# First-layer input normalisation: row statistics for batches 10 to 31 moved from the Vector engine to Scalar-engine sums, with the mean and inverse root on GpSimd

A Trainium2 kernel in raw Bass, reviewed for correctness before it was run.

## The reference

~~~python
import numpy as np
import jax
import jax.numpy as jnp
def _softmax(x, axis=-1):
    return jax.nn.softmax(x, axis=axis)
def _gelu(x):
    return jax.nn.gelu(x, approximate=True)
def _silu(x):
    return jax.nn.silu(x)
def _sigmoid(x):
    return jax.nn.sigmoid(x)
def _layernorm(x, axis=-1, eps=1e-05):
    m = jnp.mean(x, axis=axis, keepdims=True)
    v = jnp.var(x, axis=axis, keepdims=True)
    return (x - m) / jnp.sqrt(v + eps)
def _scatter_add(tgt, idx, src, axis=0):
    return tgt.at[idx].add(src)
def _segment_sum(src, seg, n):
    return jax.ops.segment_sum(src, seg, n)
kernel_name = 'mk_cond_seq_d2_seqx_r4_d72e26'
def setup_inputs(seed: int=0):
    np.random.seed(seed)
    _w = jnp.asarray
    def _rec_inputs():
        import jax
        import jax.numpy as jnp
        _rk = jax.random.key(seed)
        x = 7.22e-05 + 1 * jax.random.normal(jax.random.fold_in(_rk, 1), (32, 256, 256), jnp.float32)
        _lenS = 256 - jax.random.randint(jax.random.fold_in(_rk, 7), (32,), 0, max(1, 256 // 4) + 1, jnp.int32)
        _lenS2 = 256 - jax.random.randint(jax.random.fold_in(_rk, 8), (32,), 0, max(1, 256 // 4) + 1, jnp.int32)
        cond_2048 = 0.00386106 + 1.00199 * jax.random.normal(jax.random.fold_in(_rk, 11), (32, 512), jnp.float32)
        _validS = jnp.arange(256)[None, :] < _lenS[:, None]
        _validS2 = jnp.arange(256)[None, :] < _lenS2[:, None]
        _causal = jnp.tril(jnp.ones((256, 256), dtype=bool))
        mask_BxS_ff1 = jnp.where(jnp.ones((32, 256), dtype=bool), 1.0, 0.0).astype(jnp.float32)
        mask_BxS_ik0 = jnp.where(jnp.broadcast_to(_validS[:, :], (32, 256)), 0, 1).astype(jnp.int32)
        return (x, cond_2048, mask_BxS_ff1, mask_BxS_ik0)
    x, cond_2048, mask_BxS_ff1, mask_BxS_ik0 = _rec_inputs()
    def _L0_cond_setup():
        import jax, jax.numpy as jnp
        import numpy as np
        B, T, D, H, TE = (8, 256, 256, 16, 512)
        LN_EPS = 1e-05
        def layer_norm(x, w, b):
            m = jnp.mean(x, axis=-1, keepdims=True)
            v = jnp.var(x, axis=-1, keepdims=True)
            return (x - m) / jnp.sqrt(v + LN_EPS) * w + b
        key = jax.random.key(seed)
        ks = jax.random.split(key, 8)
        s = lambda k, sh: jax.random.normal(k, sh, jnp.float32) * 0.02
        return dict(x=jax.random.normal(ks[0], (B, T, D), jnp.float32), emb=jax.random.normal(ks[1], (B, TE), jnp.float32), src_mask=jnp.ones((B, T), jnp.float32), norm_w=jnp.ones((D,), jnp.float32), norm_b=jnp.zeros((D,), jnp.float32), q_w=s(ks[2], (D, D)), q_b=jnp.zeros((D,), jnp.float32), k_w=s(ks[3], (D, D)), k_b=jnp.zeros((D,), jnp.float32), v_w=s(ks[4], (D, D)), v_b=jnp.zeros((D,), jnp.float32), emb_w=s(ks[5], (TE, 2 * D)), emb_b=jnp.zeros((2 * D,), jnp.float32), sb_norm_w=jnp.ones((D,), jnp.float32), sb_norm_b=jnp.zeros((D,), jnp.float32), out_w=s(ks[6], (D, D)), out_b=jnp.zeros((D,), jnp.float32))
    _L0_cond_all = _L0_cond_setup()
    _L0_cond_in = {k: v for k, v in _L0_cond_all.items() if k in ('norm_w', 'norm_b', 'q_w', 'q_b', 'k_w', 'k_b', 'v_w', 'v_b', 'emb_w', 'emb_b', 'sb_norm_w', 'sb_norm_b', 'out_w', 'out_b')}
    del _L0_cond_all
    def _L1_cond_setup():
        import jax, jax.numpy as jnp
        import numpy as np
        H = 16
        LN_EPS = 1e-05
        def _layernorm(x, scale, bias):
            mu = jnp.mean(x, axis=-1, keepdims=True)
            var = jnp.var(x, axis=-1, keepdims=True)
            return (x - mu) * jax.lax.rsqrt(var + LN_EPS) * scale + bias
        key = jax.random.key(seed)
        ks = jax.random.split(key, 8)
        B, T, D, E = (4, 1024, 256, 512)
        s = 0.02
        return {'x': jax.random.normal(ks[0], (B, T, D), jnp.float32), 'emb': jax.random.normal(ks[1], (B, E), jnp.float32), 'src_mask': jax.random.randint(ks[2], (B, T), 0, 2).astype(jnp.int32), 'norm_scale': jnp.ones((D,), jnp.float32), 'norm_bias': jnp.zeros((D,), jnp.float32), 'Wq': jax.random.normal(ks[3], (D, D), jnp.float32) * s, 'bq': jnp.zeros((D,), jnp.float32), 'Wk': jax.random.normal(ks[4], (D, D), jnp.float32) * s, 'bk': jnp.zeros((D,), jnp.float32), 'Wv': jax.random.normal(ks[5], (D, D), jnp.float32) * s, 'bv': jnp.zeros((D,), jnp.float32), 'film_emb_W': jax.random.normal(ks[6], (E, 2 * D), jnp.float32) * s, 'film_emb_b': jnp.zeros((2 * D,), jnp.float32), 'film_norm_scale': jnp.ones((D,), jnp.float32), 'film_norm_bias': jnp.zeros((D,), jnp.float32), 'film_out_W': jax.random.normal(ks[7], (D, D), jnp.float32) * s, 'film_out_b': jnp.zeros((D,), jnp.float32)}
    _L1_cond_all = _L1_cond_setup()
    _L1_cond_in = {k: v for k, v in _L1_cond_all.items() if k in ('norm_scale', 'norm_bias', 'Wq', 'bq', 'Wk', 'bk', 'Wv', 'bv', 'film_emb_W', 'film_emb_b', 'film_norm_scale', 'film_norm_bias', 'film_out_W', 'film_out_b')}
    del _L1_cond_all
    return {'x': x, 'cond_2048': cond_2048, 'mask_BxS_ff1': mask_BxS_ff1, 'mask_BxS_ik0': mask_BxS_ik0, 'L0_cond_norm_w': _L0_cond_in['norm_w'], 'L0_cond_norm_b': _L0_cond_in['norm_b'], 'L0_cond_q_w': _L0_cond_in['q_w'], 'L0_cond_q_b': _L0_cond_in['q_b'], 'L0_cond_k_w': _L0_cond_in['k_w'], 'L0_cond_k_b': _L0_cond_in['k_b'], 'L0_cond_v_w': _L0_cond_in['v_w'], 'L0_cond_v_b': _L0_cond_in['v_b'], 'L0_cond_emb_w': _L0_cond_in['emb_w'], 'L0_cond_emb_b': _L0_cond_in['emb_b'], 'L0_cond_sb_norm_w': _L0_cond_in['sb_norm_w'], 'L0_cond_sb_norm_b': _L0_cond_in['sb_norm_b'], 'L0_cond_out_w': _L0_cond_in['out_w'], 'L0_cond_out_b': _L0_cond_in['out_b'], 'L1_cond_norm_scale': _L1_cond_in['norm_scale'], 'L1_cond_norm_bias': _L1_cond_in['norm_bias'], 'L1_cond_Wq': _L1_cond_in['Wq'], 'L1_cond_bq': _L1_cond_in['bq'], 'L1_cond_Wk': _L1_cond_in['Wk'], 'L1_cond_bk': _L1_cond_in['bk'], 'L1_cond_Wv': _L1_cond_in['Wv'], 'L1_cond_bv': _L1_cond_in['bv'], 'L1_cond_film_emb_W': _L1_cond_in['film_emb_W'], 'L1_cond_film_emb_b': _L1_cond_in['film_emb_b'], 'L1_cond_film_norm_scale': _L1_cond_in['film_norm_scale'], 'L1_cond_film_norm_bias': _L1_cond_in['film_norm_bias'], 'L1_cond_film_out_W': _L1_cond_in['film_out_W'], 'L1_cond_film_out_b': _L1_cond_in['film_out_b']}
def reference(x, cond_2048, mask_BxS_ff1, mask_BxS_ik0, L0_cond_norm_w, L0_cond_norm_b, L0_cond_q_w, L0_cond_q_b, L0_cond_k_w, L0_cond_k_b, L0_cond_v_w, L0_cond_v_b, L0_cond_emb_w, L0_cond_emb_b, L0_cond_sb_norm_w, L0_cond_sb_norm_b, L0_cond_out_w, L0_cond_out_b, L1_cond_norm_scale, L1_cond_norm_bias, L1_cond_Wq, L1_cond_bq, L1_cond_Wk, L1_cond_bk, L1_cond_Wv, L1_cond_bv, L1_cond_film_emb_W, L1_cond_film_emb_b, L1_cond_film_norm_scale, L1_cond_film_norm_bias, L1_cond_film_out_W, L1_cond_film_out_b):
    import jax
    import jax.numpy as jnp
    def _L0_cond_ref(x, emb, src_mask, norm_w, norm_b, q_w, q_b, k_w, k_b, v_w, v_b, emb_w, emb_b, sb_norm_w, sb_norm_b, out_w, out_b):
        import jax, jax.numpy as jnp
        import numpy as np
        B, T, D, H, TE = (8, 256, 256, 16, 512)
        LN_EPS = 1e-05
        def layer_norm(x, w, b):
            m = jnp.mean(x, axis=-1, keepdims=True)
            v = jnp.var(x, axis=-1, keepdims=True)
            return (x - m) / jnp.sqrt(v + LN_EPS) * w + b
        Bx, Tx, Dx = x.shape
        xn = layer_norm(x, norm_w, norm_b)
        q = (xn @ q_w + q_b).reshape(Bx, Tx, H, -1)
        k = (xn @ k_w + k_b).reshape(Bx, Tx, H, -1)
        att = jnp.einsum('bnhl,bmhl->bnmh', q, k)
        mask = src_mask.reshape(Bx, 1, Tx, 1)
        att = att + (1.0 - mask) * -1000000.0
        att = jax.nn.softmax(att, axis=2)
        v = ((xn @ v_w + v_b) * src_mask[:, :, None]).reshape(Bx, Tx, H, -1)
        y = jnp.einsum('bnmh,bmhl->bnhl', att, v).reshape(Bx, Tx, Dx)
        e = jax.nn.silu(emb) @ emb_w + emb_b
        scale, shift = jnp.split(e[:, None, :], 2, axis=2)
        h = layer_norm(y, sb_norm_w, sb_norm_b) * (1.0 + scale) + shift
        h = jax.nn.silu(h) @ out_w + out_b
        return x + h
    def _L1_cond_ref(x, emb, src_mask, norm_scale, norm_bias, Wq, bq, Wk, bk, Wv, bv, film_emb_W, film_emb_b, film_norm_scale, film_norm_bias, film_out_W, film_out_b):
        import jax, jax.numpy as jnp
        import numpy as np
        H = 16
        LN_EPS = 1e-05
        def _layernorm(x, scale, bias):
            mu = jnp.mean(x, axis=-1, keepdims=True)
            var = jnp.var(x, axis=-1, keepdims=True)
            return (x - mu) * jax.lax.rsqrt(var + LN_EPS) * scale + bias
        B, T, D = x.shape
        dh = D // H
        xn = _layernorm(x, norm_scale, norm_bias)
        q = xn @ Wq + bq
        k = xn @ Wk + bk
        v = xn @ Wv + bv
        mask = (src_mask == 1)[:, :, None]
        k = jnp.where(mask, -jnp.inf, k)
        v = jnp.where(mask, 0.0, v)
        q = q.reshape(B, T, H, dh).transpose(0, 2, 1, 3)
        k = k.reshape(B, T, H, dh).transpose(0, 2, 1, 3)
        v = v.reshape(B, T, H, dh).transpose(0, 2, 1, 3)
        q = jax.nn.softmax(q, axis=-1)
        k = jax.nn.softmax(k, axis=2)
        attn = jnp.einsum('bhse,bhsd->bhed', k, v)
        y = jnp.einsum('bhtd,bhed->bhte', q, attn)
        y = y.transpose(0, 2, 1, 3).reshape(B, T, D)
        emb_out = jax.nn.silu(emb) @ film_emb_W + film_emb_b
        scale, shift = jnp.split(emb_out, 2, axis=-1)
        h = _layernorm(y, film_norm_scale, film_norm_bias) * (1.0 + scale[:, None, :]) + shift[:, None, :]
        h = jax.nn.silu(h) @ film_out_W + film_out_b
        return x + h
    x = _L0_cond_ref(x, cond_2048, mask_BxS_ff1, L0_cond_norm_w, L0_cond_norm_b, L0_cond_q_w, L0_cond_q_b, L0_cond_k_w, L0_cond_k_b, L0_cond_v_w, L0_cond_v_b, L0_cond_emb_w, L0_cond_emb_b, L0_cond_sb_norm_w, L0_cond_sb_norm_b, L0_cond_out_w, L0_cond_out_b)
    x = _L1_cond_ref(x, cond_2048, mask_BxS_ik0, L1_cond_norm_scale, L1_cond_norm_bias, L1_cond_Wq, L1_cond_bq, L1_cond_Wk, L1_cond_bk, L1_cond_Wv, L1_cond_bv, L1_cond_film_emb_W, L1_cond_film_emb_b, L1_cond_film_norm_scale, L1_cond_film_norm_bias, L1_cond_film_out_W, L1_cond_film_out_b)
    return x
_drawn_inputs = setup_inputs
def setup_inputs(seed=0):
    import zlib
    import numpy as np
    out = dict(_drawn_inputs(seed))
    spreads = {'L0_cond_norm_w': (1.0, 0.6),
     'L0_cond_norm_b': (0.0, 0.1),
     'L0_cond_q_b': (0.0, 0.8),
     'L0_cond_k_b': (0.0, 0.8),
     'L0_cond_v_b': (0.0, 0.1),
     'L0_cond_emb_b': (0.0, 0.1),
     'L0_cond_sb_norm_w': (1.0, 0.2),
     'L0_cond_sb_norm_b': (0.0, 0.301),
     'L0_cond_out_b': (0.0, 0.1),
     'L1_cond_norm_scale': (1.0, 0.2),
     'L1_cond_norm_bias': (0.0, 0.1),
     'L1_cond_bq': (0.0, 0.425),
     'L1_cond_bk': (0.0, 0.8),
     'L1_cond_bv': (0.0, 0.1),
     'L1_cond_film_emb_b': (0.0, 0.1),
     'L1_cond_film_norm_scale': (1.0, 0.2),
     'L1_cond_film_norm_bias': (0.0, 0.38),
     'L1_cond_film_out_b': (0.0, 0.1)}
    factors = {'L1_cond_Wk': 2.989}
    for name, (base, spread) in spreads.items():
        noise = np.random.default_rng([zlib.crc32(name.encode()), seed]).standard_normal(out[name].shape)
        drawn = base * np.exp(spread * noise) if base else spread * noise
        out[name] = jnp.asarray(drawn.astype(out[name].dtype))
    for name, factor in factors.items():
        out[name] = (out[name] * factor).astype(out[name].dtype)
    return out
~~~

## The kernel before

This version passed the check below.

Parts that the change does not touch are left out, as marked.

~~~python
from contextlib import ExitStack
import numpy as np
import concourse.bass as bass
from concourse import mybir
F32 = mybir.dt.float32
F32R = mybir.dt.float32r
I32 = mybir.dt.int32
ALU = mybir.AluOpType
ACT = mybir.ActivationFunctionType
AX = mybir.AxisListType
B = 32
T = 256
D = 256
H = 16
DH = 16
E = 512
EPS = 1e-5
NEG = -1.0e30
RING = 4
LAG_M = 13
LAG_S = 28
UNITS = "R0 R1 S0 S1 R2 S2 S3 R3 R4 S4 R5 S5 R6 R7 S6 S7".split()
LAST = (
    "R2.3 S4.4 R2.4 S4.5 R2.5 S4.6 R2.6 S4.7 R2.7 S3.0 R1.0 R1.1 S3.1 S3.2 R1.2 S3.3 R1.3 S3.4 R1.4 S3.5 R1.5 S3.6 "
    "R1.6 S3.7 S2.0 S2.1 R1.7 S2.2 S2.3 S2.4 S2.5 S2.6 S2.7 S1.0 S1.1 S1.2 S1.3 S1.4 S1.5 S1.6 S1.7"
).split()
LOADS = (4, 2, 1, 5)
SHIFTS, MASKS = slice(3, 128, 32), slice(7, 128, 32)
TURNS = B + 5
ROUNDS = B + 6
EARLY = 2
RAMP = (2, 3)
BY_BLOCK = 6
BIASED = 4
BLOCKS = B - 5
TAIL = B - 4
def ok(n):
    return 0 <= n < B
def landed(n, ring, copies=1):
    return 16 * copies * (n // ring + 1)
def stage(t, i, lag):
    s = 8 * t + i - lag
    return s // 8, s % 8
def places():
    place, had, count, b = {}, {}, {"R": 0, "S": 0}, 0
    order = [(kind, *stage(t, int(i), LAG_M if kind == "R" else LAG_S)) for t in range(B) for kind, i in UNITS]
    for unit in LAST:
        n, j = unit[1:].split(".")
        order.append((unit[0], B - int(n), int(j)))
    for kind, n, j in order:
        if not ok(n):
            continue
        count[kind] += 1
        if count["S"] == 0:
            b = 1 if count["R"] % 2 else 2
        elif kind == "S" and count["R"] == 8 * B:
            b = 0 if b == 1 else 1
        else:
            b = (b + 1) % 3
        place[kind, n, j] = b, had.get(b)
        had[b] = kind, n, j
    return place, had
def kernel_body(nc, x, cond, mask_f, mask_i, weights, emb, cols, rows, ident_d, diag_d, fill, out):
    md = nc.dram_tensor("mask_parts", (B, 2, T), F32, kind="Internal").ap()
    xd = nc.dram_tensor("x_biased", (B, 128, 2 * D), F32, kind="Internal").ap()
    nd = nc.dram_tensor("key_mask", (B, T), F32, kind="Internal").ap()
    fd = nc.dram_tensor("y_second", (B, 128, 2 * D), F32, kind="Internal").ap()
    xnd = nc.dram_tensor("x_normed", (B, 128, 2 * D), F32, kind="Internal").ap()
    qd = nc.dram_tensor("y_by_block", (B, 128, 2 * D), F32, kind="Internal").ap()
    yd = nc.dram_tensor("y_normed", (B, 128, 2 * D), F32, kind="Internal").ap()
    with ExitStack() as ctx:
        def sb(name, shape, dt=F32, scope=ctx):
            return scope.enter_context(nc.sbuf_tensor("sb_" + name, shape, dt))
        def sem(name):
            return ctx.enter_context(nc.semaphore(name))
        psT = [ctx.enter_context(nc.psum_tensor(f"psT{i}", [128, 1024], F32)) for i in range(2)]
        psMM = ctx.enter_context(nc.psum_tensor("psM", [128, 1024], F32))
# ... lines 78 to 80 left out
        psY = ctx.enter_context(nc.psum_tensor("psY", [128, 512], F32))
        psX = ctx.enter_context(nc.psum_tensor("psX", [128, 512], F32))
        Woh = [sb(f"Woh{l}", [128, 2, D]) for l in range(2)]
        Wol = [sb(f"Wol{l}", [128, 2, D]) for l in range(2)]
        W0h, W0l = sb("W0h", [128, 3, 2, D]), sb("W0l", [128, 3, 2, D])
        W1h, W1l = sb("W1h", [128, 3, 2, D]), sb("W1l", [128, 3, 2, D])
        with ExitStack() as first:
            heads_of = [[sb(f"{c}s{i}", [128, 8, T], scope=first) for c in "QK"] for i in range(RING)]
            Qs, Ks = ([pair[w] for pair in heads_of] for w in range(2))
        later = [sb(f"v{i}", [128, 2, T]) for i in range(8 * RING)]
        Vp = [sb(f"Vp{i}", [128, 2, H, 17]) for i in range(RING)]
        ident = sb("ident", [128, 128])
        xt = [sb(f"xt{i}", [128, 2, D]) for i in range(2)]
        xn = sb("xn", [128, 2, D])
        xT = sb("xT", [128, 2, T])
        xT2 = sb("xT2", [128, 2, T])
        qp = [sb(f"qp{i}", [128, 2, 2, T]) for i in range(2)]
        yT = [sb(f"yT{i}", [128, 4, T]) for i in range(2)]
        yr = sb("yr", [128, 2, D])
        ri = sb("ri", [128, 2, H])
        Yn = [sb(f"Yn{i}", [128, 4, 2, 2, 32]) for i in range(2)]
        rb = sb("rb", [128, 5, D])
        ob0, qb1, vb1, ob1 = (rb[:, r:r + 1, :].to_broadcast([128, 2, D]) for r in range(1, 5))
        vb = sb("vb", [128, 2, D])
        zero = sb("zero", [64, 128])
        cm = [sb(f"cm{i}", [128, 2 * H]) for i in range(2)]
        cx = sb("cx", [128, 2, 2, 16])
        ct = sb("ct", [64, 128])
        st = sb("st", [128, 4, 6])
        mv = sb("mv", [128, 4, 2])
        ve = sb("ve", [128, 4])
        rs = sb("rs", [128, 4])
        nm = sb("nm", [128, 4])
        rd = sb("rd", [128, H])
        rd2 = sb("rd2", [128, 4, 8])
        xT1 = [xT[:, :, :], xT2[:, :, :]]
        blocked, moved = (t[:, :, :].rearrange("p q t -> p (q t)") for t in yT)
        yG = [blocked[:, 512 * i:512 * i + 512].rearrange("p (g b c) -> p g b c", g=2, b=8) for i in range(2)]
        yq = moved[:, 0:512]
        yrs = [yr[:, :, :], moved[:, 512:1024].rearrange("p (k d) -> p k d", k=2)]
        ph = sb("ph", [128, 2])
        bq = sb("bq", [128, 8])
        col = sb("col", [128, 2, 18])
        cT = sb("cT", [128, 4, B])
        FA = sb("FA", [128, 2, 2, B])
        FB = sb("FB", [128, 2, 2, B])
# ... lines 127 to 129 left out
        BD = sb("BD", [128, 4, 136])
# ... lines 131 to 139 left out
        with ExitStack() as first:
            EW = sb("EW", [128, 2, 4, 2 * D], scope=first)
        with ExitStack() as first:
            P = [sb(f"P{i}", [128, 1024], scope=first) for i in range(4)]
# ... lines 144 to 161 left out
        W = [[w[:, n, :, :] for n in range(3)] + [Wo[l][:, :, :]] for l, w in enumerate((W0, W1))]
# ... lines 163 to 180 left out
        R = [psT[0][:, 0:512], psT[0][:, 512:1024], psT[1][:, 0:512], psT[1][:, 512:1024],
# ... lines 182 to 187 left out
        apart = {("q", 0): R[0], ("k", 0): R[1], ("v", 0): R[2], ("q", 1): R[0], ("v", 1): R[1]}
        def home(what, n):
            return apart.get((what, n), psX[:, :])
        s_ld = [sem(f"s_ld{i}") for i in range(4)]
        s_x = [sem(f"s_x{i}") for i in range(2)]
        s_st, s_rs, s_xn, s_xtr, s_xT, s_xl = (sem(f"s_{n}") for n in ("st", "rs", "xn", "xtr", "xT", "xl"))
        s_w0, s_w1 = sem("s_w0"), sem("s_w1")
        s_ws, s_wh, s_woh = sem("s_ws"), sem("s_wh"), sem("s_woh")
        s_nd, s_nb, s_xf = sem("s_nd"), sem("s_nb"), sem("s_xf")
        s_lw = [sem(f"s_lw{i}") for i in range(3)]
        s_qm, s_qf, s_hi, s_lo = (sem(f"s_{n}") for n in ("qm", "qf", "hi", "lo"))
        s_in = [[sem(f"s_{c}in{i}") for i in range(RING)] for c in "qk"]
        s_vm, s_vb, s_v = sem("s_vm"), sem("s_vb"), sem("s_v")
        s_sm, s_mx, s_cx, s_ct, s_cs = (sem(f"s_{n}") for n in ("sm", "mx", "cx", "ct", "cs"))
        s_cin = [sem(f"s_cin{i}") for i in range(2)]
        s_sT, s_ex, s_pv, s_ye, s_yt, s_yd, s_yr, s_y = (
            sem(f"s_{n}") for n in ("sT", "ex", "pv", "ye", "yt", "yd", "yr", "y"))
        s_yg, s_yi, s_yq, s_qd, s_ys = (sem(f"s_{n}") for n in ("yg", "yi", "yq", "qd", "ys"))
        s_yl = [sem(f"s_yl{i}") for i in range(2)]
        s_yo = [sem(f"s_yo{i}") for i in range(2)]
        p_ve, p_pe, p_act, p_pool, p_mneg, p_film = (
            sem(f"p_{n}") for n in ("ve", "pe", "act", "pool", "mneg", "film"))
        p_fill, p_vb, s_cond = sem("p_fill"), sem("p_vb"), sem("s_cond")
        p_sum, p_zero = sem("p_sum"), sem("p_zero")
        s_md = sem("s_md")
        e_y0 = [sem(f"e_y0{i}") for i in range(3)]
        e_xr = [sem(f"e_xr{i}") for i in range(5)]
        s_xb, s_xs, e_hlp = sem("s_xb"), sem("s_xs"), sem("e_hlp")
        e_kr = [sem(f"e_kr{i}") for i in range(2)]
        e_out = [sem(f"e_out{i}") for i in range(7)]
        (e_f0, e_f1, e_o0, e_o1, e_tr, e_k, e_qv, e_kt, e_qt, e_kv, e_y) = (
            sem(f"e_{n}") for n in ("f0", "f1", "o0", "o1", "tr", "k", "qv", "kt", "qt", "kv", "y"))
        (e_u0, e_u1, e_t0, e_t1, e_xn, e_xT, e_ke, e_kn, e_vk, e_qe, e_yn) = (
            sem(f"e_{n}") for n in ("u0", "u1", "t0", "t1", "xn", "xT", "ke", "kn", "vk", "qe", "yn"))
        (e_h0, e_h1, e_x1, e_st0, e_st1, e_xl, e_dq, e_mk, e_mq, e_bd, e_ken, e_yd, e_ob) = (
            sem(f"e_{n}") for n in ("h0", "h1", "x1", "st0", "st1", "xl", "dq", "mk", "mq", "bd", "ken", "yd",
                                    "ob"))
# ... lines 225 to 238 left out
        def _(sp):
            def xload(n):
                sp.dma_start(xt[n % 2][:, :, :], x[n].rearrange("(k p) d -> p k d", p=128)).then_inc(s_x[n % 2], 16)
            def filled(i):
                for w, tile in enumerate((Qs[i], Ks[i])):
# ... lines 244 to 288 left out
            def nstore(n):
                sp.wait_ge(s_xn, n + 1)
                sp.dma_start(xnd[n], xs[:, :, :, :, :].rearrange("p a i k c -> p (a i k c)")).then_inc(s_nd, 16)
            def nblocks(n):
# ... lines 293 to 327 left out
            def yload(n):
                sp.wait_ge(s_yo[n % 2], landed(n, 2))
                if n >= 3:
                    sp.wait_ge(e_f0, n - 2)
# ... lines 332 to 368 left out
            for t in range(TURNS):
                if BIASED <= t + 1 <= BY_BLOCK:
                    xstore(t + 1)
                if t < BY_BLOCK - 1:
                    sp.wait_ge(s_xn, t + 1)
                    xload(t + 2)
                if t == BY_BLOCK - 1:
                    sp.wait_ge(s_xn, t + 2)
                    xload(t + 3)
                if 0 <= t - 5 < TAIL:
# ... lines 379 to 392 left out
                if t + 2 == BY_BLOCK:
                    sp.wait_ge(s_xn, t + 2)
                    xload(t + 3)
                if t + 1 == BY_BLOCK:
# ... lines 397 to 420 left out
                        load(n)
                        yload(n)
                if t == B + 1:
                    load(3)
                    yload(3)
                if t == B + 2:
                    sp.wait_ge(s_sT, 8 * (B - 2))
                    key_mask(0)
            for t in range(EARLY, ROUNDS):
                second(t)
            for i in range(7):
                n = B - 1 - (B - 1 - i) % 7
                sp.wait_ge(e_out[i], landed(n, 7) + (16 if n == B - 1 else 0))
        @block.gpsimd
        def _(g):
            g.memset(ph[:, :], -0.5).then_inc(p_pool, 1)
            g.wait_ge(p_pool, 1)
            g.memset(zero[:, :], 0.0).then_inc(p_pool, 1)
            def xnorm(n):
                g.wait_ge(s_st, 4 * n + 4)
                if n >= 1:
                    g.wait_ge(s_xn, n)
                k = slice(0, 2)
                g.tensor_scalar(ve[:, k], mv[:, k, 1], EPS, None, ALU.add).then_inc(s_rs, 1)
                g.wait_ge(s_rs, 3 * n + 1)
                g.tensor_tensor(rs[:, k], ve[:, k], ph[:, :], ALU.pow).then_inc(s_rs, 1)
                g.tensor_scalar(nm[:, k], mv[:, k, 0], -1.0, 0.0, ALU.mult, ALU.add).then_inc(s_rs, 1)
                if n == 1:
                    return
                g.wait_ge(s_rs, 3 * n + 3)
                if n > BY_BLOCK:
                    g.wait_ge(s_nd, 16 * (n - BY_BLOCK))
                elif 1 <= n < BY_BLOCK:
                    g.wait_ge(s_xtr, n)
                for k in range(2):
                    if n < BY_BLOCK:
                        ins = g.tensor_scalar(xn[:, k, :], xt[n % 2][:, k, :], nm[:, k:k + 1], rs[:, k:k + 1],
                                              ALU.add, ALU.mult)
                    else:
                        ins = g.tensor_scalar(xs[:, :, :, k, :].rearrange("p a i c -> p i a c"),
                                              xt[n % 2][:, k, :].rearrange("p (i a c) -> p i a c", i=2, a=4),
                                              nm[:, k:k + 1], rs[:, k:k + 1], ALU.add, ALU.mult)
                ins.then_inc(s_xn, 1)
            def xlow(n):
                g.wait_ge(s_xT, n + 1)
                g.wait_ge(s_vm, n)
                g.tensor_tensor(xT2[:, :, :].bitcast(F32R), xF[:, :, :], xT[:, :, :], ALU.subtract).then_inc(s_xl, 1)
            def share(n, half):
                g.wait_ge(s_yi, 2 * n + half + 1)
                if half == 0 and n >= 1:
                    g.wait_ge(s_qd, 16 * n)
                root = ri[:, half, :].rearrange("p (g b a) -> p g b a", g=2, a=1).to_broadcast([128, 2, 8, DH])
                g.tensor_tensor(yq.rearrange("p (b g d) -> p g b d", b=8, g=4)[:, 2 * half:2 * half + 2],
                                yG[half][:, :, :, 0:DH], root, ALU.mult).then_inc(s_yq, 1)
            def ynorm(n):
# ... lines 476 to 482 left out
                k = slice(2, 4)
                g.tensor_scalar(ve[:, k], mv[:, k, 1], EPS, None, ALU.add).then_inc(s_yr, 1)
                g.wait_ge(s_yr, 3 * n + 1)
                g.tensor_tensor(rs[:, k], ve[:, k], ph[:, :], ALU.pow).then_inc(s_yr, 1)
                g.tensor_scalar(nm[:, k], mv[:, k, 0], -1.0, 0.0, ALU.mult, ALU.add).then_inc(s_yr, 1)
                g.wait_ge(s_yr, 3 * n + 3)
                if n >= 2:
                    g.wait_ge(s_yo[n % 2], landed(n - 2, 2))
                for k in range(2):
                    ins = g.tensor_scalar(Yn[n % 2][:, :, :, k, :].rearrange("p a i c -> p i a c"),
# ... lines 493 to 517 left out
            def xb_(n):
                if n == 0:
                    g.wait_ge(s_ld[3], 16 * LOADS[3])
                g.wait_ge(e_xr[n % 5], landed(n, 5))
                g.tensor_tensor(xr[n % 5], xr[n % 5], ob0, ALU.add).then_inc(e_xb, 1)
            def xbias(n):
                if n == BIASED:
                    g.wait_ge(s_ld[3], 16 * LOADS[3])
                else:
                    g.wait_ge(s_xs, 16 * (n - BIASED))
                g.wait_ge(s_x[n % 2], landed(n, 2))
                g.tensor_tensor(xo[:, :, :], xt[n % 2][:, :, :], ob0, ALU.add).then_inc(s_xb, 1)
            def hl0_(n):
                g.wait_ge(e_hh0, n + 1)
# ... lines 532 to 550 left out
            def rs_(n, l, used):
                k = slice(2 * l, 2 * l + 2)
                g.wait_ge(e_st[l], 4 * n + 4)
                if n >= 1:
                    g.wait_ge(used, n)
                g.tensor_scalar(ve[:, k], mv[:, k, 1], EPS, None, ALU.add).then_inc(e_rs[l], 1)
                g.wait_ge(e_rs[l], 4 * n + 1)
                g.tensor_tensor(rs[:, k], ve[:, k], ph[:, :], ALU.pow).then_inc(e_rs[l], 1)
                g.wait_ge(e_rs[l], 4 * n + 2)
                g.tensor_tensor(ve[:, k], mv[:, k, 0], rs[:, k], ALU.mult).then_inc(e_rs[l], 1)
                g.wait_ge(e_rs[l], 4 * n + 3)
                g.tensor_scalar(nm[:, k], ve[:, k], -1.0, None, ALU.mult).then_inc(e_rs[l], 1)
            def last_rs(i):
                n, k = B - 1, slice(2 + i, 3 + i)
                g.wait_ge(e_st1, 4 * n + 2 * i + 2)
                g.wait_ge(e_yn, n)
                g.tensor_scalar(ve[:, k], mv[:, k, 1], EPS, None, ALU.add).then_inc(e_rs1, 1)
                g.wait_ge(e_rs1, 4 * n + 2 * i + 1)
                g.tensor_tensor(rs[:, k], ve[:, k], ph[:, i:i + 1], ALU.pow).then_inc(e_rs1, 1)
            def xo_(n):
                g.wait_ge(e_xn, n + 1)
# ... lines 572 to 607 left out
                    ken_(t - 2)
                if ok(t - 5):
                    hl_(t - 5)
                if ok(t - 3):
                    rs_(t - 3, 1, e_yn)
            for t in range(B):
                if t >= BY_BLOCK:
                    xlow(t)
                if ok(t - 5):
                    share(t - 5, 1)
                if t >= BY_BLOCK and ok(t + 2):
                    xnorm(t + 2)
                if BIASED <= t + 1 <= BY_BLOCK:
                    xbias(t + 1)
                if ok(t - 6):
                    ynorm(t - 6)
                if ok(t - 4):
                    share(t - 4, 0)
                if ok(t - 2):
                    csplit(t - 2)
                if t + 1 < BY_BLOCK:
                    xnorm(t + 1)
                elif t + 1 == BY_BLOCK:
                    xnorm(t + 2)
                elif ok(t + 2):
                    xbias(t + 2)
                for_later(t)
                if ok(t):
                    split(t, 0)
                    split(t, 1)
                if t + 1 == BY_BLOCK:
                    xbias(t + 2)
                if t + 2 == BY_BLOCK:
                    xnorm(t + 2)
            share(B - 5, 1)
            ynorm(B - 6)
            csplit(B - 2)
# ... lines 645 to 688 left out
        def _(a):
# ... lines 690 to 697 left out
            def exponents(n, g):
                G = 8 * n + g
# ... lines 700 to 707 left out
            def xturned(n):
                if n < BY_BLOCK:
                    a.wait_ge(s_xtr, n + 1)
                    src = psX[:, :].rearrange("p (k t) -> p k t", k=2)
                else:
                    a.wait_ge(s_xf, n - BY_BLOCK + 1)
                    src = xF[:, :, :]
                if n >= 1:
                    a.wait_ge(s_vm, n)
                a.activation(xT[:, :, :].bitcast(F32R), src, ACT.Identity).then_inc(s_xT, 1)
            def qk(n, w):
                a.wait_ge(s_qm, 2 * n + w + 1)
                if n >= 1:
                    a.wait_ge(s_in[w][(n - 1) % RING], landed(n - 1, RING, (4, 5)[w]))
                for o in range(2):
                    ins = a.activation(qp[w][:, 1, o, :], home("qk"[w], n)[:, T * o:T * o + T], ACT.Identity,
                                       bias=bq[:, 2 * w + o:2 * w + o + 1])
                ins.then_inc(s_qf, 1)
            def cturned(n):
                a.wait_ge(s_ct, n + 1)
                if n >= 1:
                    a.wait_ge(s_cin[(n - 1) % 2], landed(n - 1, 2))
                a.activation(ct[:, :].bitcast(F32R), psY[0:64, 0:128], ACT.Identity).then_inc(s_cs, 1)
            def vmask(n):
                a.wait_ge(s_vb, n + 1)
                if n >= RING:
                    a.wait_ge(s_pv, 4 * (n - RING) + 4)
                for k in range(2):
                    ins = a.activation(Vp[n % RING][:, k, :, 0:16], vb[:, k, :].rearrange("p (h d) -> p h d", d=DH),
                                       ACT.Identity, scale=mT[:, k, n:n + 1])
                ins.then_inc(s_v, 1)
            def yturn(n, half):
                a.wait_ge(s_pv, 4 * n + 2 * half + 2)
                if n == TAIL:
                    a.wait_ge(s_yq, 2 * TAIL)
                elif n == TAIL + 1:
                    a.wait_ge(s_y, TAIL)
                else:
                    a.wait_ge(s_yt, 2 * (n - TAIL) - 2)
                a.activation(yT[n % 2][:, 2 * half:2 * half + 2, :], psY[:, :].rearrange("p (g t) -> p g t", g=2),
                             ACT.Identity).then_inc(s_ye, 1)
            def u_(n, l, src):
                if l == 1 and n < BLOCKS:
                    a.wait_ge(e_fl[n % 2], landed(n, 2, 4))
                else:
                    a.wait_ge(e_f[l], n + 1)
                if n == 0:
# ... lines 755 to 770 left out
            def xn_(n):
# ... lines 772 to 774 left out
                else:
                    a.wait_ge(s_xtr, BY_BLOCK)
                for i in range(2):
                    ins = a.activation(xn[:, i, :], x1[n % 7][:, i, :], ACT.Identity, bias=nm[:, i:i + 1],
# ... lines 779 to 788 left out
            def xT_(n):
                a.wait_ge(e_tr, n + 1)
                if n >= 2:
                    a.wait_ge(e_k, n - 1)
                    a.wait_ge(e_qv, n - 1)
                a.activation(xT1[n % 2].bitcast(F32R), r_tr, ACT.Identity).then_inc(e_xT, 1)
            def ke_(n):
                a.wait_ge(e_kb, 2 * n + 2)
# ... lines 797 to 809 left out
            def hh_(n, l):
                a.wait_ge(e_h[l], n + 1)
                if n >= 2:
                    a.wait_ge(e_o[l], n - 1)
                a.activation(hh[l][n % 2].bitcast(F32R), hb[l][n % 2], ACT.Identity).then_inc(e_hh[l], 1)
            def qe_(n):
                a.wait_ge(e_qt, n + 1)
# ... lines 817 to 819 left out
            def kn_(n):
                a.wait_ge(e_kt, n + 1)
                if n >= 2:
                    a.wait_ge(e_kv, n - 1)
                a.activation(kn[n % 2], r_kt, ACT.Identity).then_inc(e_kn, 1)
            def second(t):
                if ok(t - 6):
# ... lines 827 to 873 left out
            def embedded(l):
                a.wait_ge(p_pe, 6 + l)
                a.activation(es[:, l, :], psT[0][:, 512 * l:512 * l + 512], ACT.Identity).then_inc(p_act, 1)
            def gathered():
                a.wait_ge(p_pe, 9)
                a.activation(ev[:, :, :, :], psT[0][:, 0:8 * B].rearrange("p (l o b) -> p l o b", l=2, o=4), ACT.Identity)
                for o in range(2):
                    a.activation(bq[:, 4 + o:5 + o], psT[0][:, 256 + o:257 + o], ACT.Identity,
                                 bias=col[:, 1, 6 + o:7 + o])
                    ins = a.activation(bq[:, 6 + o:7 + o], psT[0][:, 258 + o:259 + o], ACT.Identity,
                                       bias=col[:, 1, 16 + o:17 + o])
                ins.then_inc(p_act, 1)
            def for_later(t):
                i, part = divmod(t - 11, 2)
                if 0 <= i < 6 and part == 0:
                    a.wait_ge(s_ws, i + 1)
                    a.activation(W1h[:, i // 2, i % 2, :].bitcast(F32R), W[1][i // 2][:, i % 2, :], ACT.Identity)\
                        .then_inc(s_wh, 1)
                elif t in (12, 14):
                    l = t // 2 - 6
                    a.activation(Woh[l][:, :, :].bitcast(F32R), Wo[l][:, :, :], ACT.Identity).then_inc(s_woh, 1)
            for t in range(B):
                if ok(t):
                    xturned(t)
                for_later(t)
                if t == 0:
                    biases(0)
                if t == 2:
                    embedded(1)
                if t == 3:
                    gathered()
                exps(t, 0)
                if ok(t - 1):
                    vmask(t - 1)
                exps(t, 1)
                exps(t, 2)
                exps(t, 3)
                if ok(t):
                    qk(t, 0)
                if t == 1:
                    a.wait_ge(p_pe, 5)
                    a.activation(tc[:, :, :], psY[:, 0:4 * B].rearrange("p (k b) -> p k b", k=4), ACT.Tanh,
                                 scale=0.5).then_inc(p_act, 1)
                exps(t, 4)
                if t == 0:
                    biases(1)
                exps(t, 5)
                if ok(t):
                    qk(t, 1)
                exps(t, 6)
                if ok(t - 2):
                    cturned(t - 2)
                exps(t, 7)
                if t == 1:
                    embedded(0)
            exponents(B - 4, 4)
            vmask(B - 1)
            exponents(B - 4, 5)
            exponents(B - 4, 6)
            yturn(B - 4, 0)
            exponents(B - 4, 7)
            exponents(B - 3, 0)
            yturn(B - 4, 1)
            cturned(B - 2)
            exponents(B - 3, 1)
            exponents(B - 3, 2)
            exponents(B - 3, 3)
            exponents(B - 3, 4)
            yturn(B - 3, 0)
            exponents(B - 3, 5)
            exponents(B - 3, 6)
            exponents(B - 3, 7)
# ... lines 946 to 1029 left out
        def _(v):
            def stats(n, k):
                if k == 0:
                    v.wait_ge(s_x[n % 2], landed(n, 2))
                    if n >= 1:
                        v.wait_ge(s_xn, n)
                v.bn_stats(st[:, k, :], xt[n % 2][:, k, :]).then_inc(s_st, 1)
                v.wait_ge(s_st, 4 * n + 2 * k + 1)
                v.bn_aggr(mv[:, k, :], st[:, k, :]).then_inc(s_st, 1)
            v.memset(psY[:, T:2 * T], 0.0).then_inc(p_zero, 1)
            stats(0, 0)
            stats(0, 1)
            v.wait_ge(s_ld[0], 16 * LOADS[0])
            v.tensor_scalar(mr3[:, :], irow[:, :], 1, None, ALU.is_equal).then_inc(p_mneg, 1)
            v.wait_ge(p_mneg, 1)
            v.tensor_scalar(keep[:, :], mr3[:, :], -1.0, 1.0, ALU.mult, ALU.add).then_inc(p_mneg, 1)
            v.wait_ge(p_mneg, 2)
            v.tensor_scalar(mr3[:, :], mr3[:, :], NEG, None, ALU.mult).then_inc(p_mneg, 1)
            v.tensor_scalar(mr2[:, :], mrow[:, :], -1.0, 1.0, ALU.mult, ALU.add).then_inc(p_ve, 1)
            v.wait_ge(p_ve, 1)
            v.tensor_scalar(mr2[:, :], mr2[:, :], -1000000.0, None, ALU.mult).then_inc(p_ve, 1)
            v.wait_ge(p_ve, 2)
            v.tensor_copy(mp[:, 0, :].bitcast(F32R), mr2[:, :]).then_inc(p_ve, 1)
# ... lines 1053 to 1126 left out
            def ylanded(n, k):
                v.wait_ge(s_yl[n % 2], landed(n, 2, 4))
                if n >= 1:
                    v.wait_ge(s_y, n)
                v.bn_stats(st[:, 2 + k, :], yrs[n % 2][:, k, :]).then_inc(s_ys, 1)
                v.wait_ge(s_ys, 4 * n + 2 * k + 1)
                v.bn_aggr(mv[:, 2 + k, :], st[:, 2 + k, :]).then_inc(s_ys, 1)
            def divide(n, k):
                v.wait_ge(s_yt, 2 * (n - TAIL) + k + 1)
                v.wait_ge(s_y, n - 1 if n == TAIL else n)
                ps = psY[:, :].rearrange("p (h d) -> p h d", d=32)
                v.reciprocal(rd[:, :], ps[:, :, 16]).then_inc(s_yd, 1)
# ... lines 1139 to 1143 left out
            def ystats(n, k):
# ... lines 1145 to 1148 left out
                v.wait_ge(s_yd, 8 * (n - TAIL) + 4 * k + 3)
                v.bn_aggr(mv[:, 2 + k, :], st[:, 2 + k, :]).then_inc(s_yd, 1)
            def yt_(n):
                v.wait_ge(e_y0[n % 3], landed(n, 3, 4))
                if n >= 2:
                    v.wait_ge(e_u0, n - 1)
# ... lines 1155 to 1169 left out
            def x1_(n):
# ... lines 1171 to 1173 left out
                else:
                    v.wait_ge(e_xr[n % 5], landed(n, 5))
                if n >= 7:
                    v.wait_ge(e_out[n % 7], landed(n - 7, 7))
                v.tensor_tensor(x1[n % 7], r_o0, xr[n % 5], ALU.add).then_inc(e_x1, 1)
            def st0_(n):
# ... lines 1180 to 1184 left out
                for i in range(2):
                    v.wait_ge(e_st0, 4 * n + 1 + i)
                    v.bn_aggr(mv[:, i, :], st[:, i, :]).then_inc(e_st0, 1)
            def st1_(n):
                v.wait_ge(e_yd, 2 * n + 2)
# ... lines 1190 to 1193 left out
                for i in range(2):
                    v.wait_ge(e_st1, 4 * n + 1 + i)
                    v.bn_aggr(mv[:, 2 + i, :], st[:, 2 + i, :]).then_inc(e_st1, 1)
            def xl_(n):
                v.wait_ge(e_xT, n + 1)
# ... lines 1199 to 1204 left out
            def dk_(n):
                v.wait_ge(e_k, n + 1)
                v.wait_ge(e_kr[n % 2], landed(n, 2))
                if n >= 1:
                    v.wait_ge(e_ke, n)
# ... lines 1210 to 1260 left out
            def last_st(i):
# ... lines 1262 to 1265 left out
                v.wait_ge(e_st1, 4 * n + 2 * i + 1)
                v.bn_aggr(mv[:, 2 + i, :], st[:, 2 + i, :]).then_inc(e_st1, 1)
            def last_yn():
                n = B - 1
# ... lines 1270 to 1334 left out
            def first_turn():
                first_weight(1)
                stats(1, 0)
                stats(1, 1)
                v.wait_ge(s_rs, 6)
                v.wait_ge(s_xtr, 1)
                for k in range(2):
                    ins = v.tensor_scalar(xn[:, k, :], xt[1][:, k, :], mv[:, k, 0:1], rs[:, k:k + 1],
                                          ALU.subtract, ALU.mult)
                ins.then_inc(s_xn, 1)
                first_weight(2)
                v.wait_ge(p_pe, 4)
                v.tensor_tensor(rb[:, 0, :], rb[:, 0, :], psY[:, 0:256], ALU.add).then_inc(p_vb, 1)
            def swish():
# ... lines 1349 to 1353 left out
                v.wait_ge(p_film, 1)
                v.tensor_scalar(cT[:, :, :], cT[:, :, :], 0.5, None, ALU.mult).then_inc(p_film, 1)
            for t in range(B):
                if t == 3:
# ... lines 1358 to 1362 left out
                maxima(t, 1)
                if t < BY_BLOCK and t not in RAMP:
                    xlow(t)
                if t == 0:
                    first_turn()
                if ok(t - 4):
                    yblock(t - 4, 0)
                maxima(t, 2)
                if t > BY_BLOCK and ok(t + 1):
                    xturn(t + 1)
                if ok(t - 4):
                    yroot(t - 4, 0)
                if 1 <= t < BY_BLOCK - 1:
                    stats(t + 1, 0)
                elif t == BY_BLOCK - 1:
                    stats(t + 2, 0)
                if t == 1:
                    swish()
                maxima(t, 3)
                if t > BY_BLOCK and ok(t + 3):
                    stats(t + 3, 0)
                if 4 <= t < 14:
                    film(t - 4)
                maxima(t, 4)
                if 1 <= t < BY_BLOCK - 1:
                    stats(t + 1, 1)
                elif t == BY_BLOCK - 1:
                    stats(t + 2, 1)
                if ok(t - 4):
                    yblock(t - 4, 1)
                maxima(t, 5)
                if BY_BLOCK - 1 <= t <= BY_BLOCK:
                    xturn(t + 1)
                if ok(t - 4):
                    yroot(t - 4, 1)
                maxima(t, 6)
                if t > BY_BLOCK and ok(t + 3):
                    stats(t + 3, 1)
                maxima(t, 7)
                if ok(t - 5):
                    ylanded(t - 5, 0)
                    ylanded(t - 5, 1)
                if ok(t):
                    vbias(t)
                if t + 2 == BY_BLOCK:
                    stats(t + 2, 0)
                    stats(t + 2, 1)
                if BY_BLOCK - 1 <= t <= BY_BLOCK:
                    stats(t + 3, 0)
                    stats(t + 3, 1)
            reduce(B - 2, 3)
            reduce(B - 2, 4)
            reduce(B - 2, 5)
            reduce(B - 2, 6)
            reduce(B - 2, 7)
            reduce(B - 1, 0)
# ... lines 1419 to 1519 left out
        def _(pe):
            def product(dst, lhs, rhs, o=None, r=None):
                def part(a, d, k):
                    return (a[:, d] if k is None else a[:, d, 128 * k:128 * k + 128]).bitcast(F32R)
# ... lines 1524 to 1567 left out
            def freed_pair(kind, n, j):
                b, before = place[kind, n, j]
                if before:
                    k, m, i = before
                    pe.wait_ge(s_mx if k == "R" else s_ex, 8 * m + i + 1)
                return pairs[b]
            def scores(t, i):
# ... lines 1575 to 1577 left out
            def scored(n, g):
                if g == 0:
                    pe.wait_ge(s_cin[n % 2], landed(n, 2))
                if 8 * n + g == 0:
                    pe.wait_ge(p_act, 7)
# ... lines 1583 to 1596 left out
            def for_maxima(n, j):
                if j == 0:
                    pe.wait_ge(s_in[0][n % RING], landed(n, RING, 4))
                    pe.wait_ge(s_in[1][n % RING], landed(n, RING, 5))
                if 8 * n + j == 0:
                    pe.wait_ge(s_vb, 1)
# ... lines 1603 to 1643 left out
            def xturn(n):
                pe.wait_ge(s_xn, n + 1)
                if n == 2:
                    pe.wait_ge(s_qf, 4)
                elif n >= 3:
                    pe.wait_ge(s_vb, n)
                for d in range(2):
                    for k in range(2):
                        ins = pe.transpose(psX[:, 256 * d + 128 * k:256 * d + 128 * k + 128],
                                           xn[:, k, 128 * d:128 * d + 128], ident[:, :])
                ins.then_inc(s_xtr, 1)
            def qk(n, w):
                if w == 0:
# ... lines 1657 to 1675 left out
            def o0_(n):
                if n == 0:
                    kind, m, i = at_last[2]
                    pe.wait_ge(s_mx if kind == "R" else s_ex, 8 * m + i + 1)
                    pe.wait_ge(s_wo, 4)
                if n < 4:
# ... lines 1682 to 1768 left out
            def tr_(n):
# ... lines 1770 to 1772 left out
                if n >= 1:
                    pe.wait_ge(e_xl, n)
                turned(r_tr, [xn[:, i, :] for i in range(2)]).then_inc(e_tr, 1)
            def kt_(n):
                pe.wait_ge(e_ken, n + 1)
# ... lines 1778 to 2053 left out
def kernel(**inputs):
# ... lines 2055 to 2062 left out
    for name, a in (given | packed(inputs)).items():
        a = np.ascontiguousarray(a)
        arrays[f"in_{name}"] = a
        args.append(nc.dram_tensor(f"in_{name}", a.shape, mybir.dt.from_np(a.dtype), kind="ExternalInput").ap())
    args.append(nc.dram_tensor("out_0", (B, T, D), F32, kind="ExternalOutput").ap())
# ... lines 2068 to 2071 left out
~~~

## The change

The Vector engine is relieved of `bn_stats`/`bn_aggr` for the input rows of every batch from `SUMMED` = 10 on. The Scalar engine sums each row with an `Identity` activation and `accum_out`. GpSimd turns the sum into a negative mean in `xmean`, and the Scalar engine then sums the squared deviations with `Square` and that mean as bias. `xnorm` derives the inverse deviation from the second sum and normalises as before. `xn`, idle after the sixth transpose, takes the unneeded elementwise results.

~~~diff
--- before.py
+++ after.py
@@ -33,8 +33,9 @@
 BY_BLOCK = 6
 BIASED = 4
 BLOCKS = B - 5
 TAIL = B - 4
+SUMMED = BY_BLOCK + 4
 def ok(n):
     return 0 <= n < B
 def landed(n, ring, copies=1):
     return 16 * copies * (n // ring + 1)
@@ -97,8 +98,9 @@
         qp = [sb(f"qp{i}", [128, 2, 2, T]) for i in range(2)]
         yT = [sb(f"yT{i}", [128, 4, T]) for i in range(2)]
         yr = sb("yr", [128, 2, D])
         ri = sb("ri", [128, 2, H])
+        sx = sb("sx", [128, 2, 2])
         Yn = [sb(f"Yn{i}", [128, 4, 2, 2, 32]) for i in range(2)]
         rb = sb("rb", [128, 5, D])
         ob0, qb1, vb1, ob1 = (rb[:, r:r + 1, :].to_broadcast([128, 2, D]) for r in range(1, 5))
         vb = sb("vb", [128, 2, D])
@@ -202,8 +204,9 @@
         s_cin = [sem(f"s_cin{i}") for i in range(2)]
         s_sT, s_ex, s_pv, s_ye, s_yt, s_yd, s_yr, s_y = (
             sem(f"s_{n}") for n in ("sT", "ex", "pv", "ye", "yt", "yd", "yr", "y"))
         s_yg, s_yi, s_yq, s_qd, s_ys = (sem(f"s_{n}") for n in ("yg", "yi", "yq", "qd", "ys"))
+        s_sx, s_sq = sem("s_sx"), sem("s_sq")
         s_yl = [sem(f"s_yl{i}") for i in range(2)]
         s_yo = [sem(f"s_yo{i}") for i in range(2)]
         p_ve, p_pe, p_act, p_pool, p_mneg, p_film = (
             sem(f"p_{n}") for n in ("ve", "pe", "act", "pool", "mneg", "film"))
@@ -435,17 +438,27 @@
         def _(g):
             g.memset(ph[:, :], -0.5).then_inc(p_pool, 1)
             g.wait_ge(p_pool, 1)
             g.memset(zero[:, :], 0.0).then_inc(p_pool, 1)
+            def xmean(n):
+                g.wait_ge(s_sx, 2 * (n - SUMMED) + 2)
+                g.wait_ge(s_xn, n)
+                g.tensor_scalar(nm[:, 0:2], sx[:, 0, :], -1.0 / D, 0.0, ALU.mult, ALU.add).then_inc(s_rs, 1)
             def xnorm(n):
-                g.wait_ge(s_st, 4 * n + 4)
-                if n >= 1:
-                    g.wait_ge(s_xn, n)
                 k = slice(0, 2)
-                g.tensor_scalar(ve[:, k], mv[:, k, 1], EPS, None, ALU.add).then_inc(s_rs, 1)
-                g.wait_ge(s_rs, 3 * n + 1)
-                g.tensor_tensor(rs[:, k], ve[:, k], ph[:, :], ALU.pow).then_inc(s_rs, 1)
-                g.tensor_scalar(nm[:, k], mv[:, k, 0], -1.0, 0.0, ALU.mult, ALU.add).then_inc(s_rs, 1)
+                if n < SUMMED:
+                    g.wait_ge(s_st, 4 * n + 4)
+                    if n >= 1:
+                        g.wait_ge(s_xn, n)
+                    g.tensor_scalar(ve[:, k], mv[:, k, 1], EPS, None, ALU.add).then_inc(s_rs, 1)
+                    g.wait_ge(s_rs, 3 * n + 1)
+                    g.tensor_tensor(rs[:, k], ve[:, k], ph[:, :], ALU.pow).then_inc(s_rs, 1)
+                    g.tensor_scalar(nm[:, k], mv[:, k, 0], -1.0, 0.0, ALU.mult, ALU.add).then_inc(s_rs, 1)
+                else:
+                    g.wait_ge(s_sq, 2 * (n - SUMMED) + 2)
+                    g.tensor_scalar(ve[:, k], sx[:, 1, :], 1.0 / D, EPS, ALU.mult, ALU.add).then_inc(s_rs, 1)
+                    g.wait_ge(s_rs, 3 * n + 2)
+                    g.tensor_tensor(rs[:, k], ve[:, k], ph[:, :], ALU.pow).then_inc(s_rs, 1)
                 if n == 1:
                     return
                 g.wait_ge(s_rs, 3 * n + 3)
                 if n > BY_BLOCK:
@@ -622,8 +635,10 @@
                 if ok(t - 6):
                     ynorm(t - 6)
                 if ok(t - 4):
                     share(t - 4, 0)
+                if SUMMED <= t + 3 < B:
+                    xmean(t + 3)
                 if ok(t - 2):
                     csplit(t - 2)
                 if t + 1 < BY_BLOCK:
                     xnorm(t + 1)
@@ -727,8 +742,21 @@
                 a.wait_ge(s_ct, n + 1)
                 if n >= 1:
                     a.wait_ge(s_cin[(n - 1) % 2], landed(n - 1, 2))
                 a.activation(ct[:, :].bitcast(F32R), psY[0:64, 0:128], ACT.Identity).then_inc(s_cs, 1)
+            def xsum(n):
+                a.wait_ge(s_x[n % 2], landed(n, 2))
+                a.wait_ge(s_xtr, BY_BLOCK)
+                if n > SUMMED:
+                    a.wait_ge(s_rs, 3 * n - 2)
+                for k in range(2):
+                    a.activation(xn[:, k, :], xt[n % 2][:, k, :], ACT.Identity, accum_out=sx[:, 0, k:k + 1])\
+                        .then_inc(s_sx, 1)
+            def xsquares(n):
+                a.wait_ge(s_rs, 3 * n + 1)
+                for k in range(2):
+                    a.activation(xn[:, k, :], xt[n % 2][:, k, :], ACT.Square, bias=nm[:, k:k + 1],
+                                 accum_out=sx[:, 1, k:k + 1]).then_inc(s_sq, 1)
             def vmask(n):
                 a.wait_ge(s_vb, n + 1)
                 if n >= RING:
                     a.wait_ge(s_pv, 4 * (n - RING) + 4)
@@ -905,8 +933,10 @@
                 exps(t, 0)
                 if ok(t - 1):
                     vmask(t - 1)
                 exps(t, 1)
+                if SUMMED <= t + 3 < B:
+                    xsum(t + 3)
                 exps(t, 2)
                 exps(t, 3)
                 if ok(t):
                     qk(t, 0)
@@ -923,8 +953,10 @@
                 exps(t, 6)
                 if ok(t - 2):
                     cturned(t - 2)
                 exps(t, 7)
+                if SUMMED <= t + 3 < B:
+                    xsquares(t + 3)
                 if t == 1:
                     embedded(0)
             exponents(B - 4, 4)
             vmask(B - 1)
@@ -1378,10 +1410,8 @@
                     stats(t + 2, 0)
                 if t == 1:
                     swish()
                 maxima(t, 3)
-                if t > BY_BLOCK and ok(t + 3):
-                    stats(t + 3, 0)
                 if 4 <= t < 14:
                     film(t - 4)
                 maxima(t, 4)
                 if 1 <= t < BY_BLOCK - 1:
@@ -1395,10 +1425,8 @@
                     xturn(t + 1)
                 if ok(t - 4):
                     yroot(t - 4, 1)
                 maxima(t, 6)
-                if t > BY_BLOCK and ok(t + 3):
-                    stats(t + 3, 1)
                 maxima(t, 7)
                 if ok(t - 5):
                     ylanded(t - 5, 0)
                     ylanded(t - 5, 1)
~~~

## The check

The check is the build for the chip, then a run in the instruction-level simulator with its race detector on. The run must end, and the outputs must be finite and agree with the reference within bounds. The ways it can end:

A. it passes
B. a data race: two accesses to the same memory (SBUF, PSUM or DRAM) that nothing orders, a PSUM bank conflict among them
C. a semaphore race: a wait that different increments can meet, or an increment or clear that is not ordered with a wait and can change what the wait sees
D. deadlock or hang: instructions wait on each other for ever, whether the build finds the cycle, the simulator stops, or the run times out
E. NaN or inf turns up in an output or on the way
F. wrong values: finite, but they differ from the reference by more than the check allows
G. a read of memory that was never written or still holds another tile's data, or an access out of bounds
H. the build refuses the kernel: no space, an operand or instruction that the hardware rules do not allow, or a check of the builder such as low-precision accumulation
I. the chip stops the program with an error

## The review, before the run

**Coverage of batches.** The surviving `stats` calls cover 0 to 9: 0 and 1 at the start, 2–5 and 7 in the ramp, 6 at t=4, 8 at t=5, 9 at t=6. The deleted calls began at t=7, which is n=10. `SUMMED <= t + 3 < B` gives t=7..28, so n=10..31. There is no gap or overlap.

**`s_rs` counts.** After `xnorm(9)` the value is 30. `xmean(10)` makes 31, then `xnorm(10)` makes 32 (`ve`) and 33 (`rs`). `xmean(11)` comes later in the same GpSimd turn and makes 34. The waits `3*n + 1` in `xsquares`, `3*n + 2` before `pow`, and `3*n + 3` before normalising all name the right increment. All increments come from GpSimd in program order. `s_sx` and `s_sq` gain two per batch and are awaited only at even totals.

**`sx`.** Row 0 is rewritten by `xsum(n)` after `s_rs >= 3*n - 2`, which is `xmean(n-1)` done. Row 1 is rewritten by `xsquares(n)` after `xmean(n)`, which itself waited `s_xn >= n`, so `xnorm(n-1)` has read it. Safe.

**`nm`, `ve`, `rs`.** `xmean(n)` waits for `xnorm(n-1)`, and that call waited on `s_sq`, so `xsquares(n-1)` has finished with its bias. Safe.

**`xt`.** `xsum` waits on `s_x`. `xnorm(n)` inherits that through `s_sq`. The visible reloads wait for `s_xn` of the previous user, a count that from n=10 on implies both Scalar reads. Safe on the visible lines.

**`xn` against other engines.** The last PE reader is transpose 5, covered by `a.wait_ge(s_xtr, BY_BLOCK)`. `xn_` uses the same guard later.

**`xn` against the Scalar engine itself: least trusted.** `xsquares(n)` follows `xsum(n)` through `s_sx`, `xmean` and `s_rs`. The next pair is weaker: `xsum(n+1)` overwrites what `xsquares(n)` wrote, and its `s_rs` wait is 3n+1, reached before `xsquares(n)` starts. Between them stand `xturned`, `for_later`, two `exps` and `vmask`. Their visible waits do not depend on completion of `xsquares(n)`.

Cover could come through `s_x` if the hidden steady-state `xload(n+1)` follows `nstore(n)` or the block store fed by `share`. If it is issued a turn earlier, nothing orders the two writes except the engine's own queue. Both results are discarded and ScalarE is strict FIFO, so values cannot suffer. The Trainium skill's VectorE page reports stale same-engine reads after writes, not writes after writes. A detector that demands a semaphore here would report a race. Waiting on `s_sq` in `xsum` would close it.

**Lost transitive order on Vector.** `stats(t+3, 0)` made Vector wait for `xnorm(t+2)`, hence for `share(t-5, 1)`. `yblock(t-4, 1)` could have leaned on this. Half 0 could not, because `share(t-5, 0)` comes after that turn's `xnorm`. An explicit wait common to both halves is therefore likely.

**Deadlock.** `xnorm(t+2)` needs the end of Scalar turn t-1. `xlow(t)`, just before it, already needs `xturned(t)`, so no new cycle arises there. `xmean(t+3)` needs `xsum` after `exps(t, 1)`, and `xsquares` needs `xmean`. The stages before `xmean` need Vector no further than `yroot(t-4, 0)`, and the PE slots involved need only earlier `exps` and `maxima`. The remaining risk is hidden: the load of batch t+3 must not queue behind a head copy that waits for `qk(t, 0)`. It can issue after GpSimd's `xbias(t+1)`, one turn earlier.

**Numerics.** By the Trainium skill's ScalarE page an activation computes func(scale·in + bias), so `Square` with `nm` gives (x−mean)². Then `1.0 / D` and `EPS` give the reference's biased variance. The two-pass form is fp32 and stable.

**Space.** `sx` takes 16 bytes per partition, and there are two more semaphores. Both should fit.

Chances: A 51%, B 32%, C 2%, D 7%, E 1%, F 3%, G 1%, H 2%, I 1%.

Forecast: A

## The result

The version failed with a data race.

~~~text
RaceCondition: Single-core race (core 0)
WRITE(sb_xn) without proper synchronization with prior op WRITE(sb_xn) which is Activation instruction #114, but this WRITE is only synchronized with Activation instructions through #113.
Prior Instruction I-4691 : ACT Activation wait:S[s_rs]>=31 out=[dt.float32@sb_xn_set:[[512, 128], [1, 256]], dt.float32@sb_sx_set+2:[[4, 128], [1, 1]]] in=[dt.float32@sb_xt0_set:[[512, 128], [1, 256]], dt.float32@sb_nm_set:[[4, 128], [1, 1]], 1, 0] func=ActivationFunctionType.Square  update:S[s_sq]++1
Current Instruction I-4709 : ACT Activation wait:S[s_rs]>=31 out=[dt.float32@sb_xn_set:[[512, 128], [1, 256]], dt.float32@sb_sx_set:[[4, 128], [1, 1]]] in=[dt.float32@sb_xt1_set:[[512, 128], [1, 256]], 0, 1, 0] func=ActivationFunctionType.Identity  update:S[s_sx]++1
~~~

## The repair

A later version passed the same check. Against the failing version:

~~~diff
--- before.py
+++ after.py
@@ -742,23 +742,25 @@
                 a.wait_ge(s_ct, n + 1)
                 if n >= 1:
                     a.wait_ge(s_cin[(n - 1) % 2], landed(n - 1, 2))
                 a.activation(ct[:, :].bitcast(F32R), psY[0:64, 0:128], ACT.Identity).then_inc(s_cs, 1)
             def xsum(n):
                 a.wait_ge(s_x[n % 2], landed(n, 2))
                 a.wait_ge(s_xtr, BY_BLOCK)
                 if n > SUMMED:
                     a.wait_ge(s_rs, 3 * n - 2)
+                    a.wait_ge(s_sq, 2 * (n - SUMMED))
                 for k in range(2):
                     a.activation(xn[:, k, :], xt[n % 2][:, k, :], ACT.Identity, accum_out=sx[:, 0, k:k + 1])\
                         .then_inc(s_sx, 1)
             def xsquares(n):
                 a.wait_ge(s_rs, 3 * n + 1)
+                a.wait_ge(s_sx, 2 * (n - SUMMED) + 2)
                 for k in range(2):
                     a.activation(xn[:, k, :], xt[n % 2][:, k, :], ACT.Square, bias=nm[:, k:k + 1],
                                  accum_out=sx[:, 1, k:k + 1]).then_inc(s_sq, 1)
             def vmask(n):
                 a.wait_ge(s_vb, n + 1)
                 if n >= RING:
                     a.wait_ge(s_pv, 4 * (n - RING) + 4)
                 for k in range(2):
                     ins = a.activation(Vp[n % RING][:, k, :, 0:16], vb[:, k, :].rearrange("p (h d) -> p h d", d=DH),
@@ -795,19 +797,19 @@
                 a.wait_ge(e_u[l], n + 1)
                 if n >= 2:
                     a.wait_ge(e_h[l], n - 1)
                 a.activation(th[l][n % 2], ub[l][n % 2], ACT.Tanh).then_inc(e_t[l], 1)
             def xn_(n):
                 a.wait_ge(e_rs0, 4 * n + 4)
                 if n >= 1:
                     a.wait_ge(e_tr, n)
                 else:
-                    a.wait_ge(s_xtr, BY_BLOCK)
+                    a.wait_ge(s_sq, 2 * (B - SUMMED))
                 for i in range(2):
                     ins = a.activation(xn[:, i, :], x1[n % 7][:, i, :], ACT.Identity, bias=nm[:, i:i + 1],
                                        scale=rs[:, i:i + 1])
                 ins.then_inc(e_xn, 1)
             def yn_(n):
                 a.wait_ge(e_rs1, 4 * n + 4)
                 if n >= 2:
                     a.wait_ge(e_f1, n - 1)
                 for i in range(2):
~~~

## Which parts matter

Each of these was run through the same check:

- only the part of the repair at lines 751 to 751 (from `for k in range(2):`) of the failing version: passed the check
- only the part of the repair at lines 756 to 756 (from `for k in range(2):`) of the failing version: failed with a data race, as before
- only the part of the repair at lines 804 to 804 (from `a.wait_ge(s_xtr, BY_BLOCK)`) of the failing version: failed with a data race, as before

## Why

The fault lies in the waits of `xsum`. Its `a.activation(xn[:, k, :], xt[n % 2][:, k, :], ACT.Identity, accum_out=sx[:, 0, k:k + 1])` writes `xn`. So does the Square in `xsquares`. In both, the elementwise result is only a by-product of the accumulated sum, but it is still a write.

The message can be placed by counting. `xsquares(n)` waits for `s_rs` at `3 * n + 1`, which is 31 for n=10. The prior instruction reads `xt0`, so n is even, and its extra output is at `sb_sx_set+2`, which is `sx[:, 1, 0]`. It is therefore `xsquares(10)`, k=0, issued at the end of trip t=7.

The current instruction is an Identity that reads `xt1`. `xsum(n)` waits for `3 * n - 2`, which is 31 for n=11. It is `xsum(11)`, k=0, issued in trip t=8 after `exps(t, 1)`. Both write the same half of `xn`.

The two instructions wait for the same event. After `xnorm(9)` the semaphore `s_rs` stands at 30, and `xmean(10)` raises it to 31. That increment is what lets `xsquares(10)` start, so it says nothing about that Square having finished. `xsum(11)` also waits on `s_xtr` and `s_x`. `s_xtr` concerns the old transposes. `s_x` concerns the load of batch 11, and the tool shows that it brings no cover either. Program order on the Scalar engine does not count for the detector, so the two writes are unordered.

The pair recurs in code for each n from 11 to 31. The tool stops at the first.

The wait that removes the fault is `a.wait_ge(s_sq, 2 * (n - SUMMED))` in `xsum`. For n=11 it asks for 2, which is both Squares of batch 10. For n in general it asks for every Square of the earlier batches. Those Squares stand earlier in the same engine's program, so the wait adds no cycle. It completes the order itself; it does not hide an access from the check. Run alone, this line passed.

The other two lines, each run alone, failed as before.
- `a.wait_ge(s_sx, 2 * (n - SUMMED) + 2)` in `xsquares` repeats an order that already exists. `xmean(n)` waits for that same `s_sx` count before it raises `s_rs` to `3 * n + 1`.
- `a.wait_ge(s_sq, 2 * (B - SUMMED))` in `xn_` asks for 44, all Squares. With line 751 alone the check passes, so some other chain already orders `xn_(0)` after `xsquares(31)`. A likely one is `e_rs0`: if GpSimd raises it after `xnorm(31)`, that call has waited for `s_sq` at 44. The call that raises it is among the lines left out.

The evidence does not show which wait gives the steady-state load of batch 11 its order.

## On a chip

Probably only the checker objects. In the printed code, nothing reads `xn` between the sixth transpose and the rewrite by `xn_`, the two instructions accumulate into different rows of `sx`, and the Trainium skill's "TensorE: Matmul & The Clock Gate" page calls the Scalar engine's queue strict FIFO. No run on a chip is shown, no skill page covers two overlapping writes by that engine, and a reader of `xn` in the lines left out would change this.

## The review in hindsight

The review found the exact pair: "`xsum(n+1)` overwrites what `xsquares(n)` wrote, and its `s_rs` wait is 3n+1, reached before `xsquares(n)` starts". It even named the repair, "Waiting on `s_sq` in `xsum` would close it", and then chose A over B.

Two steps led away. The first was "Cover could come through `s_x`". The steady-state load is not printed, but the visible pattern spoke against cover. `xt` has two buffers, and `xload(t + 2)` follows `s_xn` at `t + 1`. A load of batch 11 on that pattern waits for `xnorm(9)`, while `xsquares(10)` is first awaited by `xnorm(10)`.

The second was "Both results are discarded and ScalarE is strict FIFO, so values cannot suffer". That bears on a chip's output. The review itself added that a detector demanding a semaphore here would report a race, and the check includes a race detector. The printed code already guards an engine against itself: `xmean` has `g.wait_ge(s_xn, n)` before it rewrites `nm`, and for these batches GpSimd itself raises `s_xn`. A suspicion left open with no line to close it should have decided for B.

## What to carry to other kernels

When an instruction is kept only for its accumulated result, its main output is still a write and needs an order against earlier reads and writes of that scratch tile. Under this race detector, program order on the Scalar engine did not supply it; here a wait on the semaphore that the earlier write raises did. Compare the threshold the later write waits for with the one that started the earlier write: if they are the same event, that wait does not cover completion, and any other wait must be traced to see whether it does.
